# A change to a kernel

A Trainium2 kernel in raw Bass. Each change is traced through the code before it is run; then its result is given, and at the end why.

## The inputs

The reference program's inputs, by name, type and shape:

~~~text
x: float32 [32, 56, 256]
ctx_2048: float32 [32, 1500, 256]
g_xattn: float32 [1]
g_ffn: float32 [1]
L0_xattn_Wq: float32 [256, 256]
L0_xattn_Wk: float32 [256, 256]
L0_xattn_Wv: float32 [256, 256]
L0_ffn_W_gate: float32 [16, 256]
L0_ffn_W_qkv: float32 [768, 256]
~~~

## The kernel

This version passes the check below. Parts that the changes do not touch are left out, as marked.

~~~python
from contextlib import ExitStack
import concourse.bass as bass
from concourse import mybir
F32 = mybir.dt.float32
F32R = mybir.dt.float32r
F16 = mybir.dt.float16
BF16 = mybir.dt.bfloat16
ALU = mybir.AluOpType
ACT = mybir.ActivationFunctionType
AX = mybir.AxisListType
P = 128
B, N, D = 32, 56, 256
M = 1500
H, DH = 32, 8
FH, FD = 16, 16
TILES = 12
MT = M // TILES
PAIRS = B // 2
HALF = 64
IC = D // P
G = 8
TRI = (H + 2) // 3
VW = DH + 1
PAIR_TILES = 2 * TILES
AHEAD_P, AHEAD_T = 3, 5
VB = 6
LN_EPS, RMS_EPS = 1e-5, 1e-6
MASKED = -3.0e38
def gated_attention_kernel(nc, x, ctx_in, g_xattn, g_ffn, wq, wk, wv, w_gate, w_qkv, out):
    with ExitStack() as stack:
        def sb(name, shape, dt=F32):
            return stack.enter_context(nc.sbuf_tensor(name, shape, dt))
        def psum(name, shape):
            return stack.enter_context(nc.psum_tensor(name, shape, F32))
        def sem(name):
            return stack.enter_context(nc.semaphore(name))
        S = psum("S", [P, 4, 512])
        PV = psum("PV", [P, 512])
        Y = psum("Y", [P, 512])
        XC = psum("XC", [P, 512])
        XK = psum("XK", [P, 512])
# ... lines 42 to 63 left out
        CH = 4
# ... lines 65 to 93 left out
        kn3 = sb("kn3", [P, H])
        kr = sb("kr", [P, 2, H])
        kc = sb("kc", [P, 2, H, DH])
        khat = sb("khat", [P, H, DH])
        kp = sb("kp", [P, 2, G, 2, 32], F16)
        kt = sb("kt", [P, G, P], F16)
        q_bd = sb("q_bd", [P, 2, G, 4, N], F16)
        prob = sb("prob", [P, 2, H * N])
        pvs = sb("pvs", [P, 504])
        rden = sb("rden", [P, H])
        rdg = sb("rdg", [P, H])
        att = sb("att", [P, H, DH])
        xn2 = sb("xn2", [P, D])
        xt2 = sb("xt2", [P, IC, P])
        qt2 = sb("qt2", [P, 2, P])
        gmax = sb("gmax", [P, 1])
        gdif = sb("gdif", [P, FH])
        gexp = sb("gexp", [P, FH])
        gsum = sb("gsum", [P, 1])
# ... lines 113 to 137 left out
        q_tr, q_te, q_mm, q_cp, q_sqd, q_msd, q_lnd, q_r0, q_hat, q_hi, q_lo, q_t4, q_done = map(sem, (
            "q_tr", "q_te", "q_mm", "q_cp", "q_sqd", "q_msd", "q_lnd", "q_r0", "q_hat", "q_hi", "q_lo", "q_t4",
            "q_done"))
        ctx_loaded = [sem("ctx_loaded0"), sem("ctx_loaded1")]
        t1_done, cth_ready, ctl_ready, proj_done, sq_done, ms_done, me_done, kln_done, r0_done = map(sem, (
            "t1_done", "cth_ready", "ctl_ready", "proj_done", "sq_done", "ms_done", "me_done", "kln_done",
            "r0_done"))
        newton, khat_done, hi_done, lo_done, t2_done, kt_ready = map(sem, (
            "newton", "khat_done", "hi_done", "lo_done", "t2_done", "kt_ready"))
        y_free = sem("y_free")
        sca_done, scb_done, expa_done, expb_done, qbd_ready = map(sem, (
            "sca_done", "scb_done", "expa_done", "expb_done", "qbd_ready"))
        pv_done, pvs_ready, sel_done, pv_free, den_done, rdg_done, x1_done = map(sem, (
            "pv_done", "pvs_ready", "sel_done", "pv_free", "den_done", "rdg_done", "x1_done"))
        f_xn, f_t1, f_xt, f_proj, f_gate, f_qt = map(sem, (
            "f_xn", "f_t1", "f_xt", "f_proj", "f_gate", "f_qt"))
        f_gdif, f_gexp, f_kv, f_rep, f_t2, f_kst, f_ksb, f_vsb, f_att, f_smax, f_sdif, f_exp = map(sem, (
            "f_gdif", "f_gexp", "f_kv", "f_rep", "f_t2", "f_kst", "f_ksb", "f_vsb", "f_att", "f_smax", "f_sdif",
            "f_exp"))
        f_t3, f_pt, f_y, f_ry, f_out, f_stored = map(sem, ("f_t3", "f_pt", "f_y", "f_ry", "f_out", "f_stored"))
        def ffn_store(sp):
            with sp.Fori(0, PAIRS) as t:
                sp.wait_ge(f_out, t + 1)
                for j in range(2):
                    sp.dma_start(out[bass.ds(t * 2 + j, 1)].rearrange("o n d -> (o n) d"),
                                 xs[HALF * j:HALF * j + N, bass.ds(t, 1)].rearrange("p o d -> p (o d)")
                                 ).then_inc(f_stored, 16)
            sp.wait_ge(f_stored, 16 * B)
        def ffn_gpsimd(pool):
            with pool.Fori(0, PAIRS) as t:
                pool.wait_ge(f_kst, t + 1)
                nc.gpsimd.tensor_tensor(
                    ks_bd[:], ks_t[:].rearrange("p (j o k) -> p j o k", j=2, o=1)[:, :, :, 0:N]
                    .broadcast_to((P, 2, 8, N)),
                    mask8[:].rearrange("p (j h o) -> p j h o", j=1, o=1).broadcast_to((P, 2, 8, N)), ALU.mult
                ).then_inc(f_ksb, 1)
        def norm_estimate(act, which):
            act.wait_ge(ln_ve, which + 1)
            nc.scalar.activation(vln[:, which], ve[:, which], ACT.Ln).then_inc(ln_ln, 1)
            act.wait_ge(ln_ln, which + 1)
            nc.scalar.activation(rst[:, which], vln[:, which], ACT.Exp, scale=-0.5).then_inc(ln_r0, 1)
        def newton_step(dve, y, arg, tmp, base):
            nc.vector.tensor_tensor(tmp, y, y, ALU.mult).then_inc(nw, 1)
            dve.wait_ge(nw, base + 1)
            nc.vector.scalar_tensor_tensor(tmp, tmp, -0.5, arg, ALU.mult, ALU.mult).then_inc(nw, 1)
            dve.wait_ge(nw, base + 2)
            nc.vector.scalar_tensor_tensor(y, tmp, 1.5, y, ALU.add, ALU.mult).then_inc(nw, 1)
            dve.wait_ge(nw, base + 3)
        def layer_norm(dve, which, nw_base):
            for t in range(PAIRS):
                nc.vector.bn_stats(stats[:, which, t], xs[:, t]).then_inc(ln_stat, 1)
            for t in range(PAIRS):
                dve.wait_ge(ln_stat, which * PAIRS + t + 1)
                nc.vector.bn_aggr(mv[:, which, t], stats[:, which, t]).then_inc(ln_agg, 1)
            dve.wait_ge(ln_agg, (which + 1) * PAIRS)
            nc.vector.tensor_scalar(ve[:, which], mv[:, which, :, 1], LN_EPS, None, ALU.add).then_inc(ln_ve, 1)
            dve.wait_ge(ln_r0, which + 1)
            newton_step(dve, rst[:, which], ve[:, which], nt[:, 0:PAIRS], nw_base)
        def normed(dst, which, t):
            tile = bass.ds(t, 1)
            return nc.vector.tensor_scalar(
                dst, xs[:, tile].rearrange("p o d -> p (o d)"), mv[:, which, tile, 0], rst[:, which, tile],
                ALU.subtract, ALU.mult)
        def ffn_scalar(act):
            norm_estimate(act, 1)
            with act.Fori(0, PAIRS) as t:
                act.wait_ge(f_t1, t + 1)
                nc.scalar.copy(xt2[:], x_ctx).then_inc(f_xt, 1)
                act.wait_ge(f_proj, t + 1)
                nc.scalar.copy(qt2[:], XK[:, 0:256].rearrange("p (c m) -> p c m", c=2)).then_inc(f_qt, 1)
                act.wait_ge(f_gdif, t + 1)
                nc.scalar.activation(gexp[:], gdif[:], ACT.Exp).then_inc(f_gexp, 1)
                act.wait_ge(f_t2, t + 1)
                nc.scalar.copy(ks_t[:], XC[:, 256:384]).then_inc(f_kst, 1)
                act.wait_ge(f_sdif, t + 1)
                nc.scalar.activation(pr[:, :, 0:N], sdif[:], ACT.Exp, scale=FD ** -0.5).then_inc(f_exp, 1)
                act.wait_ge(f_t3, t + 1)
                nc.scalar.copy(pt[:].rearrange("p (a h) q -> p a (h q)", a=2), S[:, 2:4]).then_inc(f_pt, 1)
        def ffn_vector(dve):
            dve.wait_ge(x1_done, B)
            layer_norm(dve, 1, 3 + 3 * CH)
            with dve.Fori(0, PAIRS) as t:
                row = xs[:, bass.ds(t, 1)].rearrange("p o d -> p (o d)")
                normed(xn2[:], 1, t).then_inc(f_xn, 1)
                logits = XK[:, 256:256 + FH]
                dve.wait_ge(f_proj, t + 1)
                dve.wait_ge(f_qt, t + 1)
                nc.vector.tensor_reduce(gmax[:], logits, AX.X, ALU.max).then_inc(f_gate, 1)
                dve.wait_ge(f_gate, t * 8 + 1)
                nc.vector.tensor_scalar(gdif[:], logits, gmax[:], None, ALU.subtract).then_inc(f_gdif, 1)
                nc.vector.scalar_tensor_tensor(gkey[:], logits, gmax[:], first[:], ALU.is_equal, ALU.mult
                                               ).then_inc(f_gate, 1)
                dve.wait_ge(f_gate, t * 8 + 2)
                nc.vector.tensor_reduce(gkmax[:], gkey[:], AX.X, ALU.max).then_inc(f_gate, 1)
                dve.wait_ge(f_gate, t * 8 + 3)
                nc.vector.tensor_scalar(pick[:], gkey[:], gkmax[:], None, ALU.is_equal).then_inc(f_gate, 1)
                dve.wait_ge(f_gate, t * 8 + 4)
                nc.vector.tensor_tensor(kvm[:], Y[:].rearrange("p (e h d) -> p e h d", e=2, h=FH),
                                        pick[:].rearrange("p (e h o) -> p e h o", e=1, o=1)
                                        .broadcast_to((P, 2, FH, FD)), ALU.mult).then_inc(f_gate, 1)
                dve.wait_ge(f_gate, t * 8 + 5)
                nc.vector.tensor_reduce(kvs[:], kvm[:].rearrange("p e h d -> p e d h"), AX.X, ALU.add
                                        ).then_inc(f_kv, 1)
                dve.wait_ge(f_kv, t + 1)
                nc.vector.tensor_copy(ks_rep[:], kvs[:, 0:1].broadcast_to((P, 8, FD))).then_inc(f_rep, 1)
                dve.wait_ge(f_gexp, t + 1)
                nc.vector.tensor_reduce(gsum[:], gexp[:], AX.X, ALU.add).then_inc(f_gate, 1)
                dve.wait_ge(f_gate, t * 8 + 6)
                nc.vector.reciprocal(top1[:], gsum[:]).then_inc(f_gate, 1)
                dve.wait_ge(f_gate, t * 8 + 7)
                nc.vector.tensor_scalar(vsh[:], kvs[:, 1], top1[:], None, ALU.mult).then_inc(f_gate, 1)
                dve.wait_ge(f_gate, t * 8 + 8)
                for j in range(2):
                    for h in range(2):
                        tail = nc.vector.tensor_copy(vs_bd[HALF * h:HALF * h + HALF, j, h, 0:FD],
                                                     vsh[HALF * j:HALF * j + HALF])
                tail.then_inc(f_vsb, 1)
                scores = S[:, 0:2, 0:8 * N].rearrange("p c (h k) -> p c h k", h=8)
                dve.wait_ge(f_att, t + 1)
                nc.vector.tensor_reduce(smax[:].rearrange("p (c h) -> p c h", c=2), scores, AX.X, ALU.max
                                        ).then_inc(f_smax, 1)
                dve.wait_ge(f_smax, t + 1)
                nc.vector.tensor_tensor(sdif[:].rearrange("p (c h) k -> p c h k", c=2), scores,
                                        smax[:].rearrange("p (c h o) -> p c h o", c=2, o=1)
                                        .broadcast_to((P, 2, 8, N)), ALU.subtract).then_inc(f_sdif, 1)
                got = PV[:, 0:FH * (FD + 1)].rearrange("p (h c) -> p h c", c=FD + 1)
                dve.wait_ge(f_y, t + 1)
                nc.vector.reciprocal(ry[:], got[:, :, FD]).then_inc(f_ry, 1)
                dve.wait_ge(f_ry, t * 3 + 1)
                nc.vector.tensor_scalar(ry[:], ry[:], tg[:, 1:2], None, ALU.mult).then_inc(f_ry, 1)
                dve.wait_ge(f_ry, t * 3 + 2)
                nc.vector.tensor_tensor(yo[:], got[:, :, 0:FD], ry[:].rearrange("p (h o) -> p h o", o=1)
                                        .broadcast_to((P, FH, FD)), ALU.mult).then_inc(f_ry, 1)
                dve.wait_ge(f_ry, t * 3 + 3)
                nc.vector.tensor_tensor(row, row, yo[:].rearrange("p h d -> p (h d)"), ALU.add).then_inc(f_out, 1)
        def ffn_tensor(pe):
            pe.wait_ge(kt_ready, B * TILES + 1)
            pe.wait_ge(x1_done, B)
            with pe.Fori(0, PAIRS) as t:
                pe.wait_ge(f_xn, t + 1)
                for c in range(IC):
                    tail = nc.tensor.transpose(x_ctx[:, c], xn2[:, c * P:c * P + P], ident[:])
                tail.then_inc(f_t1, 1)
                pe.wait_ge(f_xt, t + 1)
                for c in range(IC):
                    nc.tensor.matmul(XK[:, 256:256 + FH], xt2[:, c], wg_t[:, c], start=(c == 0),
                                     stop=(c == IC - 1))
                for o in range(2):
                    for c in range(IC):
                        nc.tensor.matmul(XK[:, o * P:o * P + P], wqkv_t[:, c, o * P:o * P + P], xt2[:, c],
                                         start=(c == 0), stop=(c == IC - 1))
                for c in range(IC):
                    tail = nc.tensor.matmul(Y[:], xt2[:, c], wqkv_t[:, c, D:3 * D], start=(c == 0),
                                            stop=(c == IC - 1))
                tail.then_inc(f_proj, 1)
                pe.wait_ge(f_rep, t + 1)
                nc.tensor.transpose(XC[:, 256:384], ks_rep[:].rearrange("p h d -> p (h d)"), ident[:]
                                    ).then_inc(f_t2, 1)
                pe.wait_ge(f_qt, t + 1)
                pe.wait_ge(f_ksb, t + 1)
                for c in range(2):
                    for j in range(2):
                        dst = S[HALF * j:HALF * j + HALF, c, 0:8 * N]
                        nc.tensor.matmul(dst, qt2[:, c, HALF * j:HALF * j + HALF],
                                         ks_bd[:, j].rearrange("p h k -> p (h k)"), start=True, stop=False)
                        tail = nc.tensor.matmul(dst, causal[:], spread[:].rearrange("p h k -> p (h k)"),
                                                start=False, stop=True)
                tail.then_inc(f_att, 1)
                pe.wait_ge(f_exp, t + 1)
                for h in range(8):
                    tail = nc.tensor.transpose(S[:, 2 + h // 4, (h % 4) * P:(h % 4 + 1) * P],
                                               pr[:, 2 * h:2 * h + 2].rearrange("p a k -> p (a k)"), ident[:])
                tail.then_inc(f_t3, 1)
                pe.wait_ge(f_pt, t + 1)
                pe.wait_ge(f_vsb, t + 1)
                for h in range(8):
                    for j in range(2):
                        tail = nc.tensor.matmul(
                            PV[HALF * j:HALF * j + HALF, h * 2 * (FD + 1):(h + 1) * 2 * (FD + 1)],
                            pt[:, h, HALF * j:HALF * j + HALF], vs_bd[:, j].rearrange("p h d -> p (h d)"),
                            start=True, stop=True)
                tail.then_inc(f_y, 1)
        block = stack.enter_context(nc.Block())
        N_LOADS = 9
        @block.sync
        def _(sp):
            sp.wait_ge(s_mem, 1)
            for j in range(2):
                sp.dma_start(xs[HALF * j:HALF * j + N], x.rearrange("(p j) n d -> j n p d", j=2)[j]).then_inc(s_ld, 16)
            sp.dma_start(wn_q[:], wq.rearrange("(r p) i -> p r i", p=P)).then_inc(s_ld, 16)
            sp.dma_start(wn_kv[:, 0], wk.rearrange("(r p) i -> p r i", p=P)).then_inc(s_ld, 16)
            sp.dma_start(wn_kv[:, 1], wv.rearrange("(r p) i -> p r i", p=P)).then_inc(s_ld, 16)
            sp.dma_start(wn_qkv[:], w_qkv.rearrange("(r p) i -> p r i", p=P)).then_inc(s_ld, 16)
            sp.dma_start(wn_g[:], w_gate).then_inc(s_ld, 16)
            sp.dma_start(gates[:, 0:1], g_xattn.rearrange("(o a) -> o a", o=1).broadcast_to((P, 1))).then_inc(s_ld, 16)
            sp.dma_start(gates[:, 1:2], g_ffn.rearrange("(o a) -> o a", o=1).broadcast_to((P, 1))).then_inc(s_ld, 16)
            rows = ctx_in.rearrange("b (p t) d -> b p t d", t=TILES)
            for b in range(2):
                sp.dma_start(cx[0:MT, b], rows[b]).then_inc(ctx_loaded[b], 16)
            with sp.Fori(0, PAIRS - 1) as pair:
                for b in range(2):
                    sp.wait_ge(t1_done, pair * PAIR_TILES + TILES * (b + 1))
                    sp.dma_start(cx[0:MT, b], rows[bass.ds(pair * 2 + (2 + b), 1)].rearrange("o p t d -> (o p) t d")
                                 ).then_inc(ctx_loaded[b], 16)
            sp.wait_ge(t1_done, B * TILES - TILES)
            sp.dma_start(cx[0:MT, 0], rows[0]).then_inc(ctx_loaded[0], 16)
            ffn_store(sp)
        @block.gpsimd
        def _(pool):
            nc.gpsimd.memset(c_eps[:], RMS_EPS)
            nc.gpsimd.memset(c_half[:], -0.5)
            nc.gpsimd.memset(c_three[:], 1.5)
            nc.gpsimd.memset(ident[:], 0.0).then_inc(s_id, 1)
            pool.wait_ge(s_id, 1)
            nc.gpsimd.affine_select(out=ident[:], in_=ident[:], compare_op=ALU.not_equal, fill=1.0, base=0,
                                    pattern=[[-1, P]], channel_multiplier=1).then_inc(s_id, 1)
            nc.gpsimd.memset(causal[:], 0.0).then_inc(s_id, 1)
            pool.wait_ge(s_id, 3)
            nc.gpsimd.affine_select(out=causal[:], in_=causal[:], compare_op=ALU.is_ge, fill=MASKED, base=0,
                                    pattern=[[1, HALF]], channel_multiplier=-1).then_inc(s_id, 1)
            def build_q(par, pair):
                src = q_t[:, :, bass.ds(pair, 1), HALF * par:HALF * par + N]
                nc.gpsimd.tensor_tensor(
                    q_bd[:, par], src.rearrange("p g o n -> p g o n").broadcast_to((P, G, 4, N)),
                    mask_q[:].rearrange("p (o h) n -> p o h n", o=1).broadcast_to((P, G, 4, N)),
                    ALU.mult).then_inc(qbd_ready, 1)
            def keys_rsqrt(T, k):
                pool.wait_ge(ms_done, T + 1)
                nc.gpsimd.tensor_tensor(kme[:, k % 2], kms[:, k % 2], c_eps[:], ALU.add).then_inc(me_done, 1)
                pool.wait_ge(me_done, T + 1)
                pool.wait_ge(r0_done, T + 1)
                nc.gpsimd.tensor_tensor(kmh[:], kme[:, k % 2], c_half[:], ALU.mult)
                nc.gpsimd.tensor_tensor(kn1[:], kr0[:, k % 2], kr0[:, k % 2], ALU.mult).then_inc(newton, 1)
                pool.wait_ge(newton, T * 4 + 1)
                nc.gpsimd.tensor_tensor(kn2[:], kn1[:], kmh[:], ALU.mult).then_inc(newton, 1)
                pool.wait_ge(newton, T * 4 + 2)
                nc.gpsimd.tensor_tensor(kn3[:], kn2[:], c_three[:], ALU.add).then_inc(newton, 1)
                pool.wait_ge(newton, T * 4 + 3)
                nc.gpsimd.tensor_tensor(kr[:, k % 2], kn3[:], kr0[:, k % 2], ALU.mult).then_inc(newton, 1)
            pool.wait_ge(s_const, 1)
            pool.wait_ge(q_done, CH)
            build_q(0, 0)
            for k in range(AHEAD_P):
                keys_rsqrt(k, k)
            with pool.Fori(0, PAIRS) as pair:
                T0 = pool.snap(pair * PAIR_TILES)
                for par in range(2):
                    for i in range(TILES):
                        t = par * TILES + i
                        keys_rsqrt(T0 + (t + 3), t + 3)
                        if i == 2:
                            build_q(1 - par, pair + par)
            ffn_gpsimd(pool)
        @block.scalar
        def _(act):
            act.wait_ge(s_ld, 16 * N_LOADS)
            nc.scalar.activation(tg[:], gates[:], ACT.Tanh).then_inc(s_tanh, 1)
            nc.scalar.preload_act_table_set("natural_log_exp_and_others")
            act.wait_ge(s_wt, 1)
            nc.scalar.copy(wq_t[:].rearrange("p c (r o) -> p c r o", r=2),
                           S[:, 2].rearrange("p (c r o) -> p c r o", c=IC, r=2)).then_inc(s_wc, 1)
            for n, bank in enumerate((S[:, 3], Y, XK)):
                nc.scalar.copy(wqkv_t[:, :, n * 256:n * 256 + 256].rearrange("p c (r o) -> p c r o", r=2),
                               bank[:].rearrange("p (c r o) -> p c r o", c=IC, r=2)).then_inc(s_wc, 1)
            nc.scalar.copy(wg_t[:], XC[:, 0:IC * FH].rearrange("p (c o) -> p c o", c=IC)).then_inc(s_wc, 1)
            norm_estimate(act, 0)
            with act.Fori(0, CH) as c:
                act.wait_ge(q_tr, c + 1)
                nc.scalar.copy(xn_t[:].rearrange("p (a u) c m -> p a (u c m)", a=2), S[:, 0:2]).then_inc(q_te, 1)
                act.wait_ge(q_mm, c + 1)
                nc.scalar.activation(q_sq[:].rearrange("p (a h) d -> p a (h d)", a=2), S[:, 2:4], ACT.Square,
                                     scale=DH ** -0.5).then_inc(q_sqd, 1)
                nc.scalar.copy(q_sb[:].rearrange("p (a h) d -> p a (h d)", a=2), S[:, 2:4]).then_inc(q_cp, 1)
                act.wait_ge(q_msd, c + 1)
                nc.scalar.activation(q_ln[:], q_ms[:], ACT.Ln).then_inc(q_lnd, 1)
                act.wait_ge(q_lnd, c + 1)
                nc.scalar.activation(q_r[:], q_ln[:], ACT.Exp, scale=-0.5).then_inc(q_r0, 1)
            def drain_projection(T, k):
                act.wait_ge(proj_done, T + 1)
                nc.scalar.copy(v9[:, k % VB, 0:H * VW].rearrange("p (h c) -> p h c", c=VW)[:, :, 0:DH],
                               Y[:, 256:512].rearrange("p (h d) -> p h d", d=DH))
                y_keys = Y[:, 0:256].rearrange("p (h d) -> p h d", d=DH)
                nc.scalar.activation(ksq[:, k % 2], y_keys, ACT.Square, scale=DH ** -0.5).then_inc(sq_done, 1)
                if k >= 2:
                    act.wait_ge(khat_done, T - 1)
                nc.scalar.copy(kc[:, k % 2], y_keys).then_inc(y_free, 1)
            def context_hi(T, k):
                act.wait_ge(t1_done, T + 1)
                nc.scalar.copy(cth[:, k % 2], x_ctx).then_inc(cth_ready, 1)
            def keys_estimate(T, k):
                act.wait_ge(me_done, T + 1)
                nc.scalar.activation(kln[:, k % 2], kme[:, k % 2], ACT.Ln).then_inc(kln_done, 1)
                act.wait_ge(kln_done, T + 1)
                nc.scalar.activation(kr0[:, k % 2], kln[:, k % 2], ACT.Exp, scale=-0.5).then_inc(r0_done, 1)
            def exps(T, k, half, scores, done):
                act.wait_ge(scores, T + 1)
                dst = prob[0:MT, k % 2, half * 896:half * 896 + 896].rearrange("p (a n) -> p a n", a=2)
                nc.scalar.activation(dst, S[0:MT, 2 * half:2 * half + 2, 0:448], ACT.Exp,
                                     scale=DH ** -0.5).then_inc(done, 1)
            act.wait_ge(q_cp, CH)
            nc.scalar.copy(kln[:, 0], q_ln[:, 0:H]).then_inc(expa_done, 1)
            nc.scalar.copy(kln[:, 1], q_ln[:, 0:H]).then_inc(expb_done, 1)
            context_hi(0, 0)
            for k in range(AHEAD_P):
                context_hi(k + 1, k + 1)
                drain_projection(k, k)
                keys_estimate(k, k)
            context_hi(4, 4)
            with act.Fori(0, PAIRS) as pair:
                T0 = act.snap(pair * PAIR_TILES)
                for par in range(2):
                    for i in range(TILES):
                        t = par * TILES + i
                        T = T0 + t
                        if i < TILES - 1:
                            drain_projection(T + 3, t + 3)
                            exps(T, t, 0, sca_done, expa_done)
                            context_hi(T + 5, t + 5)
                            keys_estimate(T + 3, t + 3)
                            exps(T, t, 1, scb_done, expb_done)
                        else:
                            exps(T, t, 0, sca_done, expa_done)
                            exps(T, t, 1, scb_done, expb_done)
                            act.wait_ge(pv_done, pair * 2 + (par + 1))
                            nc.scalar.copy(pvs[:], PV[:, 0:504]).then_inc(pvs_ready, 1)
                            drain_projection(T + 3, t + 3)
                            context_hi(T + 5, t + 5)
                            keys_estimate(T + 3, t + 3)
            ffn_scalar(act)
        @block.vector
        def _(dve):
            nc.vector.memset(xs[:], 0.0)
            nc.vector.memset(cx[96:P], 0.0).then_inc(s_mem, 1)
            nc.vector.memset(v9[:], 1.0)
            nc.vector.memset(q_t[:, :, PAIRS], 0.0)
            nc.vector.memset(pr[:], 0.0)
            nc.vector.memset(vs_bd[:], 0.0).then_inc(s_vz, 1)
# ... lines 475 to 507 left out
            with dve.Fori(0, CH) as c:
# ... lines 509 to 512 left out
                dve.wait_ge(q_hat, c * 3 + 1)
                nc.vector.tensor_scalar(q_ms[:], q_ms[:], RMS_EPS, None, ALU.add).then_inc(q_msd, 1)
                dve.wait_ge(q_r0, c + 1)
                newton_step(dve, q_r[:], q_ms[:], nt[:], c * 3 + 3)
                dve.wait_ge(q_cp, c + 1)
                nc.vector.tensor_tensor(q_sb[:], q_sb[:], q_r[:].rearrange("p (h o) -> p h o", o=1)
                                        .broadcast_to((P, CH * H, DH)), ALU.mult).then_inc(q_hat, 1)
                dve.wait_ge(q_hat, c * 3 + 2)
                hat = q_sb[:].rearrange("p (g o h) d -> p g o (h d)", o=1, h=4).broadcast_to((P, CH * G, 2, 32))
# ... lines 522 to 529 left out
                tail.then_inc(q_done, 1)
            def context_lo(T, k):
                dve.wait_ge(cth_ready, T + 1)
                nc.vector.tensor_tensor(ctl[:, k % 2], x_ctx, cth[:, k % 2].bitcast(F32), ALU.subtract
                                        ).then_inc(ctl_ready, 1)
            def keys_ms(T, k):
                dve.wait_ge(sq_done, T + 1)
                nc.vector.tensor_reduce(kms[:, k % 2], ksq[:, k % 2], AX.X, ALU.add).then_inc(ms_done, 1)
            def keys_norm(T, k):
                dve.wait_ge(newton, T * 4 + 4)
                nc.vector.tensor_tensor(khat[:], kc[:, k % 2],
                                        kr[:, k % 2].rearrange("p (h o) -> p h o", o=1).broadcast_to((P, H, DH)),
                                        ALU.mult).then_inc(khat_done, 1)
            hat = khat[:].rearrange("p (g h) d -> p g (h d)", h=4)
            def keys_hi(T, k):
                dve.wait_ge(khat_done, T + 1)
                nc.vector.tensor_copy(kp[:, k % 2, :, 0], hat).then_inc(hi_done, 1)
            def keys_lo(T, k):
                dve.wait_ge(hi_done, T + 1)
                nc.vector.tensor_tensor(kp[:, k % 2, :, 1], hat, kp[:, k % 2, :, 0], ALU.subtract
                                        ).then_inc(lo_done, 1)
            def keys_spread(T, k):
                dve.wait_ge(t2_done, T + 1)
                for odd in range(2):
                    for dst in range(2):
                        tail = nc.vector.tensor_copy(
                            kt[HALF * dst:HALF * dst + HALF].rearrange("p (c o) m -> p c o m", o=2)[:, :, odd],
                            x_key[HALF * odd:HALF * odd + HALF])
                tail.then_inc(kt_ready, 1)
            def normalise(par, pair):
                rows = slice(HALF * par, HALF * par + N)
                got = PV[rows, 0:H * VW].rearrange("p (h c) -> p h c", c=VW)
                n = pair * 2 + (par + 1)
                dve.wait_ge(sel_done, n)
                nc.vector.reciprocal(rden[rows], got[:, :, DH]).then_inc(den_done, 1)
                dve.wait_ge(den_done, n)
                nc.vector.tensor_scalar(rdg[rows], rden[rows], tg[rows, 0:1], None, ALU.mult).then_inc(rdg_done, 1)
                dve.wait_ge(rdg_done, n)
                nc.vector.tensor_tensor(att[rows], got[:, :, 0:DH], rdg[rows].rearrange("p (h o) -> p h o", o=1)
                                        .broadcast_to((N, H, DH)), ALU.mult).then_inc(pv_free, 1)
                dve.wait_ge(pv_free, n + 1)
                row = xs[rows, bass.ds(pair, 1)].rearrange("p o d -> p (o d)")
                nc.vector.tensor_tensor(row, row, att[rows].rearrange("p h d -> p (h d)"), ALU.add
                                        ).then_inc(x1_done, 1)
            dve.wait_ge(q_done, CH)
            nc.vector.memset(PV[:], 1.0).then_inc(pv_free, 1)
            dve.wait_ge(s_tanh, 1)
            context_lo(0, 0)
            context_lo(1, 1)
            for k in range(AHEAD_P):
                keys_ms(k, k)
                context_lo(k + 2, k + 2)
                if k < 2:
                    keys_norm(k, k)
                    keys_hi(k, k)
                    keys_lo(k, k)
            keys_spread(0, 0)
            with dve.Fori(0, PAIRS) as pair:
                T0 = dve.snap(pair * PAIR_TILES)
                for par in range(2):
                    for i in range(TILES):
                        t = par * TILES + i
                        T = T0 + t
                        last = i == TILES - 1
                        if not last:
                            keys_ms(T + 3, t + 3)
                        keys_spread(T + 1, t + 1)
                        keys_norm(T + 2, t + 2)
                        if not last:
                            context_lo(T + 5, t + 5)
                        keys_hi(T + 2, t + 2)
                        keys_lo(T + 2, t + 2)
                        if last:
                            keys_ms(T + 3, t + 3)
                            context_lo(T + 5, t + 5)
                            normalise(par, pair)
            ffn_vector(dve)
        @block.tensor
        def _(pe):
            pe.wait_ge(s_id, 4)
            pe.wait_ge(s_ld, 16 * N_LOADS)
            for w in range(2):
                for c in range(IC):
                    for r in range(2):
                        nc.tensor.transpose(S[:, w, (c * 2 + r) * P:(c * 2 + r + 1) * P],
# ... lines 615 to 628 left out
            with pe.Fori(0, CH) as c:
# ... lines 630 to 644 left out
                        tail = nc.tensor.transpose(bank[:].bitcast(F16)[:, g * P:g * P + P],
                                                   q4[:, u, g].rearrange("p a r -> p (a r)"), ident16[:])
                tail.then_inc(q_t4, 1)
                pe.wait_ge(q_done, c + 1)
            def context_transpose(T, k):
                tile = k % TILES
                for c in range(IC):
                    tail = nc.tensor.transpose(x_ctx[:, c], cx[:, (k // TILES) % 2, tile, c * P:c * P + P], ident[:])
                tail.then_inc(t1_done, 1)
            def project(k, part):
                steps = [(a, w, c) for a, w in ((cth, w_hi), (cth, w_lo), (ctl, w_hi)) for c in range(IC)]
                for n, (a, w, c) in list(enumerate(steps))[3 * part:3 * part + 3]:
                    tail = nc.tensor.matmul(Y[:], a[:, k % 2, c], w[:, c].rearrange("p e h d -> p (e h d)"),
                                            start=(n == 0), stop=(n == len(steps) - 1))
                if part:
                    tail.then_inc(proj_done, 1)
            def key_transpose(T, k):
                for c in range(4):
                    tail = nc.tensor.transpose(x_key[:, c], kp[:, k % 2, 2 * c:2 * c + 2].rearrange(
                        "p g a r -> p (g a r)"), ident16[:])
                tail.then_inc(t2_done, 1)
            def score(par, half, done):
                for g in range(4 * half, 4 * half + 4):
                    tail = nc.tensor.matmul(S[:, g // 2, (g % 2) * 4 * N:(g % 2 + 1) * 4 * N], kt[:, g],
                                            q_bd[:, par, g].rearrange("p h n -> p (h n)"), start=True, stop=True)
                tail.then_inc(done, 1)
            def weigh(k, done=None):
                tile = k % TILES
                for j in range(TRI):
                    quad, slot = j % 4, j // 4
                    n = min(3 * N, H * N - 3 * N * j)
                    tail = nc.tensor.matmul(PV[32 * quad:32 * quad + 32, slot * 3 * N:slot * 3 * N + n],
                                            v9[0:MT, k % VB, j * 3 * VW:j * 3 * VW + 32],
                                            prob[0:MT, k % 2, j * 3 * N:j * 3 * N + n],
                                            start=(tile == 0 and slot == 0), stop=(tile == TILES - 1),
                                            skip_group_check=True)
                if done is not None:
                    tail.then_inc(done, 1)
            def select(par):
                for slot in range(3):
                    for a in range(3):
                        dst = PV[HALF * par:HALF * par + N, 0:36 * VW].rearrange("p (s i a c) -> p s a i c", s=3, i=4,
                                                                                a=3)[:, slot, a]
                        tail = nc.tensor.matmul(
                            dst, pvs[:, slot * 3 * N + a * N:slot * 3 * N + a * N + N],
                            ident[:].rearrange("p (i r) -> p i r", r=32)[:, :, a * VW:a * VW + VW],
                            start=True, stop=True)
                tail.then_inc(sel_done, 1)
            pe.wait_ge(ctx_loaded[0], 16)
            context_transpose(0, 0)
            for k in range(AHEAD_P):
                pe.wait_ge(ctl_ready, k + 1)
                context_transpose(k + 1, k + 1)
                if k > 0:
                    pe.wait_ge(y_free, k)
                project(k, 0)
                project(k, 1)
            pe.wait_ge(ctl_ready, 4)
            context_transpose(4, 4)
            pe.wait_ge(lo_done, 1)
            key_transpose(0, 0)
            with pe.Fori(0, PAIRS) as pair:
                T0 = pe.snap(pair * PAIR_TILES)
                for par in range(2):
                    for i in range(TILES):
                        t = par * TILES + i
                        T = T0 + t
                        last = i == TILES - 1
                        if not last:
                            pe.wait_ge(y_free, T + 3)
                            project(t + 3, 0)
                            project(t + 3, 1)
                        if i == 0:
                            pe.wait_ge(qbd_ready, pair * 2 + (par + 1))
                        pe.wait_ge(kt_ready, T + 1)
                        pe.wait_ge(expa_done, T + 1)
                        score(par, 0, sca_done)
                        pe.wait_ge(expb_done, T + 1)
                        score(par, 1, scb_done)
                        if i == TILES - AHEAD_T:
                            pe.wait_ge(ctx_loaded[1 - par], (pair + (1 + par)) * 16)
                        if not last:
                            pe.wait_ge(ctl_ready, T + 5)
                            context_transpose(T + 5, t + 5)
                        pe.wait_ge(lo_done, T + 2)
                        key_transpose(T + 1, t + 1)
                        if i == 1:
                            pe.wait_ge(pv_free, pair * 2 + (par + 1))
                        if i > 0:
                            weigh(t - 1)
                        if last:
                            pe.wait_ge(y_free, T + 3)
                            project(t + 3, 0)
                            pe.wait_ge(expa_done, T + 2)
                            pe.wait_ge(expb_done, T + 2)
                            weigh(t, pv_done)
                            project(t + 3, 1)
                            pe.wait_ge(ctl_ready, T + 5)
                            context_transpose(T + 5, t + 5)
                            pe.wait_ge(pvs_ready, pair * 2 + (par + 1))
                            select(par)
            ffn_tensor(pe)
_INS = ["x", "ctx_2048", "g_xattn", "g_ffn", "L0_xattn_Wq", "L0_xattn_Wk", "L0_xattn_Wv", "L0_ffn_W_gate",
        "L0_ffn_W_qkv"]
def kernel(**inputs):
    import numpy as _np
    import concourse.bacc as _bacc
    from concourse import mybir as _mybir
    from concourse.bass_utils import run_bass_kernel_spmd as _run
    nc = _bacc.Bacc("TRN2", target_bir_lowering=False, num_devices=1)
    arrays, args = {}, []
    for name in _INS:
        a = _np.ascontiguousarray(inputs[name])
        arrays[f"in_{name}_dram"] = a
        args.append(nc.dram_tensor(f"in_{name}_dram", a.shape, _mybir.dt.from_np(a.dtype), kind="ExternalInput").ap())
    args.append(nc.dram_tensor("out_0_dram", (B, N, D), _mybir.dt.float32, kind="ExternalOutput").ap())
# ... lines 761 to 764 left out
~~~

## The check

Each version is built for the chip and then run in the instruction-level simulator with its race detector on. The run must end, and the outputs must be finite and agree with the reference within bounds. A version can fail by a data race, a semaphore race, a deadlock, NaN or inf, wrong values, a read of memory that it has not written, or a refusal by the build. The simulator fills memory that was never written with NaN and refuses most reads of bytes that still belong to an earlier tile. The race detector takes semaphore waits and drains, with what follows from them, as order. Queue order serves between TensorE's matmuls and transposes, except in the row-tile case below; on another engine it does not order a compute instruction's write after an earlier compute instruction's read, whatever the distance. It also counts as data races, when nothing orders them, two engines on one PSUM bank and 32-partition quadrant, reads included; two matmuls from different row tiles of one tiling mode into one bank and quadrant; and two Pool instructions in which different Q7 cores both read or both write the same 16 partitions, the cores being counted from each operand's start partition. A wait on an engine's compute instruction covers its earlier compute instructions. Most reads of SBUF or PSUM bytes last written under another tensor's name are refused, padding included.

## Change 1, to the kernel above

~~~diff
--- before.py
+++ after.py
@@ -100,6 +100,7 @@
         q_bd = sb("q_bd", [P, 2, G, 4, N], F16)
         prob = sb("prob", [P, 2, H * N])
         pvs = sb("pvs", [P, 504])
+        got = sb("got", [P, H * VW])
         rden = sb("rden", [P, H])
         rdg = sb("rdg", [P, H])
         att = sb("att", [P, H, DH])
@@ -149,6 +150,7 @@
             "sca_done", "scb_done", "expa_done", "expb_done", "qbd_ready"))
         pv_done, pvs_ready, sel_done, pv_free, den_done, rdg_done, x1_done = map(sem, (
             "pv_done", "pvs_ready", "sel_done", "pv_free", "den_done", "rdg_done", "x1_done"))
+        att_done = sem("att_done")
         f_xn, f_t1, f_xt, f_proj, f_gate, f_qt = map(sem, (
             "f_xn", "f_t1", "f_xt", "f_proj", "f_gate", "f_qt"))
         f_gdif, f_gexp, f_kv, f_rep, f_t2, f_kst, f_ksb, f_vsb, f_att, f_smax, f_sdif, f_exp = map(sem, (
@@ -377,16 +379,15 @@
             pool.wait_ge(s_const, 1)
             pool.wait_ge(q_done, CH)
             build_q(0, 0)
-            for k in range(AHEAD_P):
+            for k in range(AHEAD_P + 1):
                 keys_rsqrt(k, k)
             with pool.Fori(0, PAIRS) as pair:
                 T0 = pool.snap(pair * PAIR_TILES)
-                for par in range(2):
-                    for i in range(TILES):
-                        t = par * TILES + i
-                        keys_rsqrt(T0 + (t + 3), t + 3)
-                        if i == 2:
-                            build_q(1 - par, pair + par)
+                for k in range(1, PAIR_TILES + 1):
+                    keys_rsqrt(T0 + (k + AHEAD_P), k + AHEAD_P)
+                    if k % TILES == 2:
+                        par = k // TILES
+                        build_q(1 - par, pair + par)
             ffn_gpsimd(pool)
         @block.scalar
         def _(act):
@@ -443,26 +444,24 @@
                 drain_projection(k, k)
                 keys_estimate(k, k)
             context_hi(4, 4)
+            def act_step(T, k, pair):
+                drain_projection(T + 3, k + 3)
+                if k and k % TILES == 0:
+                    act.wait_ge(pv_done, pair * 2 + k // TILES)
+                    nc.scalar.copy(pvs[:], PV[:, 0:504]).then_inc(pvs_ready, 1)
+                exps(T, k, 0, sca_done, expa_done)
+                context_hi(T + 5, k + 5)
+                exps(T, k, 1, scb_done, expb_done)
+                keys_estimate(T + 3, k + 3)
+                if k and k % TILES == 0:
+                    rows = slice(HALF * (k // TILES - 1), HALF * (k // TILES - 1) + N)
+                    act.wait_ge(sel_done, pair * 2 + k // TILES)
+                    nc.scalar.copy(got[rows], PV[rows, 0:H * VW]).then_inc(pv_free, 1)
+            act_step(0, 0, 0)
             with act.Fori(0, PAIRS) as pair:
                 T0 = act.snap(pair * PAIR_TILES)
-                for par in range(2):
-                    for i in range(TILES):
-                        t = par * TILES + i
-                        T = T0 + t
-                        if i < TILES - 1:
-                            drain_projection(T + 3, t + 3)
-                            exps(T, t, 0, sca_done, expa_done)
-                            context_hi(T + 5, t + 5)
-                            keys_estimate(T + 3, t + 3)
-                            exps(T, t, 1, scb_done, expb_done)
-                        else:
-                            exps(T, t, 0, sca_done, expa_done)
-                            exps(T, t, 1, scb_done, expb_done)
-                            act.wait_ge(pv_done, pair * 2 + (par + 1))
-                            nc.scalar.copy(pvs[:], PV[:, 0:504]).then_inc(pvs_ready, 1)
-                            drain_projection(T + 3, t + 3)
-                            context_hi(T + 5, t + 5)
-                            keys_estimate(T + 3, t + 3)
+                for k in range(1, PAIR_TILES + 1):
+                    act_step(T0 + k, k, pair)
             ffn_scalar(act)
         @block.vector
         def _(dve):
@@ -558,19 +557,28 @@
                 tail.then_inc(kt_ready, 1)
             def normalise(par, pair):
                 rows = slice(HALF * par, HALF * par + N)
-                got = PV[rows, 0:H * VW].rearrange("p (h c) -> p h c", c=VW)
+                sums = got[rows].rearrange("p (h c) -> p h c", c=VW)
                 n = pair * 2 + (par + 1)
-                dve.wait_ge(sel_done, n)
-                nc.vector.reciprocal(rden[rows], got[:, :, DH]).then_inc(den_done, 1)
+                dve.wait_ge(pv_free, n + 1)
+                nc.vector.reciprocal(rden[rows], sums[:, :, DH]).then_inc(den_done, 1)
                 dve.wait_ge(den_done, n)
                 nc.vector.tensor_scalar(rdg[rows], rden[rows], tg[rows, 0:1], None, ALU.mult).then_inc(rdg_done, 1)
                 dve.wait_ge(rdg_done, n)
-                nc.vector.tensor_tensor(att[rows], got[:, :, 0:DH], rdg[rows].rearrange("p (h o) -> p h o", o=1)
-                                        .broadcast_to((N, H, DH)), ALU.mult).then_inc(pv_free, 1)
-                dve.wait_ge(pv_free, n + 1)
+                nc.vector.tensor_tensor(att[rows], sums[:, :, 0:DH], rdg[rows].rearrange("p (h o) -> p h o", o=1)
+                                        .broadcast_to((N, H, DH)), ALU.mult).then_inc(att_done, 1)
+                dve.wait_ge(att_done, n)
                 row = xs[rows, bass.ds(pair, 1)].rearrange("p o d -> p (o d)")
                 nc.vector.tensor_tensor(row, row, att[rows].rearrange("p h d -> p (h d)"), ALU.add
                                         ).then_inc(x1_done, 1)
+            def dve_step(T, k, pair):
+                keys_ms(T + 3, k + 3)
+                keys_spread(T + 1, k + 1)
+                keys_norm(T + 2, k + 2)
+                context_lo(T + 5, k + 5)
+                keys_hi(T + 2, k + 2)
+                keys_lo(T + 2, k + 2)
+                if k and k % TILES == 0:
+                    normalise(k // TILES - 1, pair)
             dve.wait_ge(q_done, CH)
             nc.vector.memset(PV[:], 1.0).then_inc(pv_free, 1)
             dve.wait_ge(s_tanh, 1)
@@ -584,25 +592,11 @@
                     keys_hi(k, k)
                     keys_lo(k, k)
             keys_spread(0, 0)
+            dve_step(0, 0, 0)
             with dve.Fori(0, PAIRS) as pair:
                 T0 = dve.snap(pair * PAIR_TILES)
-                for par in range(2):
-                    for i in range(TILES):
-                        t = par * TILES + i
-                        T = T0 + t
-                        last = i == TILES - 1
-                        if not last:
-                            keys_ms(T + 3, t + 3)
-                        keys_spread(T + 1, t + 1)
-                        keys_norm(T + 2, t + 2)
-                        if not last:
-                            context_lo(T + 5, t + 5)
-                        keys_hi(T + 2, t + 2)
-                        keys_lo(T + 2, t + 2)
-                        if last:
-                            keys_ms(T + 3, t + 3)
-                            context_lo(T + 5, t + 5)
-                            normalise(par, pair)
+                for k in range(1, PAIR_TILES + 1):
+                    dve_step(T0 + k, k, pair)
             ffn_vector(dve)
         @block.tensor
         def _(pe):
@@ -651,13 +645,12 @@
                 for c in range(IC):
                     tail = nc.tensor.transpose(x_ctx[:, c], cx[:, (k // TILES) % 2, tile, c * P:c * P + P], ident[:])
                 tail.then_inc(t1_done, 1)
-            def project(k, part):
+            def project(k):
                 steps = [(a, w, c) for a, w in ((cth, w_hi), (cth, w_lo), (ctl, w_hi)) for c in range(IC)]
-                for n, (a, w, c) in list(enumerate(steps))[3 * part:3 * part + 3]:
+                for n, (a, w, c) in enumerate(steps):
                     tail = nc.tensor.matmul(Y[:], a[:, k % 2, c], w[:, c].rearrange("p e h d -> p (e h d)"),
                                             start=(n == 0), stop=(n == len(steps) - 1))
-                if part:
-                    tail.then_inc(proj_done, 1)
+                tail.then_inc(proj_done, 1)
             def key_transpose(T, k):
                 for c in range(4):
                     tail = nc.tensor.transpose(x_key[:, c], kp[:, k % 2, 2 * c:2 * c + 2].rearrange(
@@ -668,7 +661,7 @@
                     tail = nc.tensor.matmul(S[:, g // 2, (g % 2) * 4 * N:(g % 2 + 1) * 4 * N], kt[:, g],
                                             q_bd[:, par, g].rearrange("p h n -> p (h n)"), start=True, stop=True)
                 tail.then_inc(done, 1)
-            def weigh(k, done=None):
+            def weigh(k):
                 tile = k % TILES
                 for j in range(TRI):
                     quad, slot = j % 4, j // 4
@@ -678,8 +671,8 @@
                                             prob[0:MT, k % 2, j * 3 * N:j * 3 * N + n],
                                             start=(tile == 0 and slot == 0), stop=(tile == TILES - 1),
                                             skip_group_check=True)
-                if done is not None:
-                    tail.then_inc(done, 1)
+                if tile == TILES - 1:
+                    tail.then_inc(pv_done, 1)
             def select(par):
                 for slot in range(3):
                     for a in range(3):
@@ -697,52 +690,44 @@
                 context_transpose(k + 1, k + 1)
                 if k > 0:
                     pe.wait_ge(y_free, k)
-                project(k, 0)
-                project(k, 1)
+                project(k)
             pe.wait_ge(ctl_ready, 4)
             context_transpose(4, 4)
             pe.wait_ge(lo_done, 1)
             key_transpose(0, 0)
+            def pe_step(T, k, pair):
+                par = (k // TILES) % 2
+                ends = k > 0 and k % TILES == 0
+                pe.wait_ge(y_free, T + 3)
+                project(k + 3)
+                if ends:
+                    pe.wait_ge(expb_done, T + 1)
+                    weigh(k - 1)
+                if k % TILES == 0:
+                    pe.wait_ge(qbd_ready, pair * 2 + (k // TILES + 1))
+                pe.wait_ge(kt_ready, T + 1)
+                pe.wait_ge(expa_done, T + 1)
+                score(par, 0, sca_done)
+                pe.wait_ge(expb_done, T + 1)
+                score(par, 1, scb_done)
+                if (k + AHEAD_T) % TILES == 0:
+                    pe.wait_ge(ctx_loaded[1 - par], (pair + (1 + par)) * 16)
+                pe.wait_ge(ctl_ready, T + 5)
+                context_transpose(T + 5, k + 5)
+                if ends:
+                    pe.wait_ge(pvs_ready, pair * 2 + k // TILES)
+                    select(k // TILES - 1)
+                pe.wait_ge(lo_done, T + 2)
+                key_transpose(T + 1, k + 1)
+                if k % TILES == 1:
+                    pe.wait_ge(pv_free, pair * 2 + (k // TILES + 1))
+                if k > 0 and not ends:
+                    weigh(k - 1)
+            pe_step(0, 0, 0)
             with pe.Fori(0, PAIRS) as pair:
                 T0 = pe.snap(pair * PAIR_TILES)
-                for par in range(2):
-                    for i in range(TILES):
-                        t = par * TILES + i
-                        T = T0 + t
-                        last = i == TILES - 1
-                        if not last:
-                            pe.wait_ge(y_free, T + 3)
-                            project(t + 3, 0)
-                            project(t + 3, 1)
-                        if i == 0:
-                            pe.wait_ge(qbd_ready, pair * 2 + (par + 1))
-                        pe.wait_ge(kt_ready, T + 1)
-                        pe.wait_ge(expa_done, T + 1)
-                        score(par, 0, sca_done)
-                        pe.wait_ge(expb_done, T + 1)
-                        score(par, 1, scb_done)
-                        if i == TILES - AHEAD_T:
-                            pe.wait_ge(ctx_loaded[1 - par], (pair + (1 + par)) * 16)
-                        if not last:
-                            pe.wait_ge(ctl_ready, T + 5)
-                            context_transpose(T + 5, t + 5)
-                        pe.wait_ge(lo_done, T + 2)
-                        key_transpose(T + 1, t + 1)
-                        if i == 1:
-                            pe.wait_ge(pv_free, pair * 2 + (par + 1))
-                        if i > 0:
-                            weigh(t - 1)
-                        if last:
-                            pe.wait_ge(y_free, T + 3)
-                            project(t + 3, 0)
-                            pe.wait_ge(expa_done, T + 2)
-                            pe.wait_ge(expb_done, T + 2)
-                            weigh(t, pv_done)
-                            project(t + 3, 1)
-                            pe.wait_ge(ctl_ready, T + 5)
-                            context_transpose(T + 5, t + 5)
-                            pe.wait_ge(pvs_ready, pair * 2 + (par + 1))
-                            select(par)
+                for k in range(1, PAIR_TILES + 1):
+                    pe_step(T0 + k, k, pair)
             ffn_tensor(pe)
 _INS = ["x", "ctx_2048", "g_xattn", "g_ffn", "L0_xattn_Wq", "L0_xattn_Wk", "L0_xattn_Wv", "L0_ffn_W_gate",
         "L0_ffn_W_qkv"]
~~~

### Trace

1. Hunks in order.
- New SBUF tensor `got` [P, 288] fp32, 1152 bytes per partition.
- New semaphore `att_done`.
- Pool: the prologue runs k = 0..3. The loop runs k = 1..24 with `keys_rsqrt(T0 + (k + AHEAD_P), ...)`, and `build_q` at k = 2 and 14.
- ACT: `act_step` for T = 0, then k = 1..24. It now copies PV to `got` and increments `pv_free`.
- DVE: `normalise` reads `got` and counts on `att_done`. `dve_step` is uniform.
- PE: `project` is whole. `weigh` increments `pv_done` itself at tile 11. `pe_step` does the last weigh and the select of a half one step later.

2. Tile coverage. `T0 = pair * 24`, k = 1..24, plus step 0, gives T = 0..384 on PE, ACT and DVE. Pool covers tiles 0..3, then 4..387 (360 + 27). ACT's last `keys_estimate(T + 3)` is tile 387, waiting `me_done` 388, and Pool's tile 387 supplies it. Pool's `r0_done` 388 comes from that same estimate. DVE's last `keys_ms` is 387, from `sq_done` 388, which `drain_projection(387)` gives after `project(387)`. The counts meet.

3. Does the extra step 384 read missing data? `score(par...)` has par = (24 // 12) % 2 = 0 and waits `qbd_ready` 15*2 + 3 = 33. Builds number 1 + 2*16 = 33. The last is `build_q(0, 16)`, on the slice that `memset(q_t[:, :, PAIRS], 0.0)` fills. `context_transpose(389, 29)` reads buffer 0, tile 5. The wait at k = 19 was (15 + 2)*16 = 272, and loads of buffer 0 are 1 + 15 + 1 = 17, so 272. Its prob is never weighed. All of it is finite and supplied.

4. Index parity at the back edge. k = 24 uses v9 slot 27 % 6 = 3, prob 0 and cth slot 29 % 2 = 1. The next trip's k = 1 uses v9 slot 4, prob 1, cth slot 0 and context tile 6. `weigh(k - 1)` at k = 1 is weigh(0): tile 0, prob 0, v9 slot 0, where T0 (a multiple of 24) put them. At k = 24 it is weigh(23), tile 11, so `pv_done` increments. Over 16 pairs that is 32, matching `pair * 2 + k // TILES`.

5. Could the half boundary deadlock? Take T = 12. PE waits `y_free` 15 (drain of tile 14, ACT step 11), then `project(15)`. It waits `expb_done` 13; with the one seed increment this is `exps(11, 1)`, ACT step 11. It weighs 11 and raises `pv_done` 1. ACT step 12 drains 15 (`proj_done` 16 is met; `khat_done` 14 is `keys_norm(13)` in DVE step 11), waits `pv_done` 1, and copies pvs. PE meanwhile needs `kt_ready` 13 (spread 12, DVE step 11), `qbd_ready` 2 (Pool k = 2), and `ctl_ready` 17 (lo 16, DVE step 11). Then comes `pvs_ready` 1, which ACT raised before it needed score 12. Select runs. ACT's waits follow: `sca_done` 13, `t1_done` 18, `scb_done` 13, `me_done` 16, `sel_done` 1. `me_done` 16 needs only DVE's first instruction of step 12. No cycle.

6. DVE in step 12: `keys_spread(13)` needs `t2_done` 14. PE's `key_transpose(13)` comes after select and waits `lo_done` 14, which is DVE step 11. `keys_norm(14)` needs newton 60, from Pool's tile 14, whose estimate ACT made in step 11. `normalise(0, 0)` waits `pv_free` 2, ACT's copy. This closes too.

7. Is PV ever touched by two engines? ACT reads all of PV after `pv_done`; PE's next PV write is select, after `pvs_ready`. ACT reads `PV[rows, 0:H * VW]` after `sel_done`; PE's next PV write is `weigh(12)` at k = 13 behind `pv_free` pair*2 + 2. The DVE memset gives 1 and the first copy 2, so the number is exact. For k = 25, meaning k = 1 of pair 1, the wait is 3, after copies at k = 12 and 24. DVE no longer touches PV inside the loop.

8. `pv_free` now has increments from DVE and ACT. Can a wait be met by either? The memset's increment satisfies PE's first wait of 1. ACT's first increment follows `sel_done` 1, which follows that wait. The values arrive in one possible order, so no semaphore race.

9. `got`: ACT writes 56 rows at start 0 or 64, fp32, PSUM to SBUF, legal. DVE reads the same rows after `pv_free` n + 1. Rewriting comes 24 tiles later; ACT by then has waited `khat_done` values from later DVE steps, which cover the reads. `att` is read by the add after `att_done` n, one increment per half. Its next write follows many `t2_done` waits that rest on later `lo_done`.

10. Other buffers under the new order.
- prob: `exps(T, 0)` overwrites tile T-2, weighed in PE step T-1, covered by `sca_done` T+1.
- v9: drain of T+3 overwrites T-3, weighed in step T-2, covered by `proj_done`.
- ksq: drain of T+3 overwrites what `keys_ms(T+1)` read; ACT passed `me_done` T+3 at the end of step T-1, although the estimate now follows the second exps.
- khat: `keys_norm(T+2)` follows `t2_done` T+2, hence `lo_done` T+2, hence `keys_lo(T+1)`.
- kr: Pool's tile T+3 follows `ms_done` T+4, after `keys_norm(T+1)`.
- kt: spread T+1 follows key_transpose T+1, after score T.
- cth and ctl: `context_hi(T+5)` waits `t1_done` T+6, after `project(T+3)` and `ctl_ready` T+5.
- q_bd: `build_q(1, pair)` follows tile T0+5's `ms_done`, hence project in step T0+2, after score T0-1.

11. Hand-over to the last phase. PE waits `kt_ready` 385, one short of the new final 386. What does 386 protect? x_key, read by `keys_spread(385)`. The first FFN write waits `f_xn`, a later DVE instruction, covering it. Writes of XK, Y and S come after `f_xt`, which covers ACT's drain of 387 and exps of 384. PV was last read by ACT, also before `f_xt`. `x1_done` reaches 32.

12. The definitions of `v9` and `q_t` are left out, so the full SBUF sum cannot be formed; growth is 1152 bytes. `select` still follows the group's last weigh and precedes the next `start`, so the written-bits are handled as before: the next weigh's slot-0 matmuls clear all four quadrants.

13. Weighing: every count, the boundary cycle and the extra tile closed. The riskiest new access is ACT's read of PV into `got` beside PE's next weigh; `pe.wait_ge(pv_free, pair * 2 + (k // TILES + 1))` closes it. The residual doubt is the unseen allocations. The forecast is a pass.

Verdict before the run: it passes the check (chance of passing: 88 in 100).

### Result

The version passed the check.

## Why change 1 passed

A near version failed with a data race:

~~~text
RaceCondition: Single-core race (core 0)
READ(prob) without proper synchronization with prior op WRITE(prob) which is Activation instruction #142, but this READ is only synchronized with Activation instructions through #141.
Prior Instruction I-1047 : ACT Activation wait:S[sca_done]>=R[Activation_tmp_963] out=[dt.float32@prob_set+1792:[[3584, 125], [1, 896]]] in=[dt.float32@S_set:[[2048, 125], [512, 2], [1, 448]], 0, 0.3535533905932738, 0] func=ActivationFunctionType.Exp  update:S[expa_done]++1
[cut]
~~~

From that version to this one:

~~~diff
--- before.py
+++ after.py
@@ -702,4 +702,5 @@
                 project(k + 3)
                 if ends:
+                    pe.wait_ge(expb_done, T + 1)
                     weigh(k - 1)
                 if k % TILES == 0:
~~~

At a half boundary, `pe_step` moves the half's last `weigh(k - 1)` ahead of the scores, so the `expb_done` wait between score halves comes too late for it. The placement is kept right by `pe.wait_ge(expb_done, T + 1)` directly before that weigh.

At T = 12 the value is 13. One seed increment plus `exps` of tiles 0 to 11 gives 13, so the wait covers the second half of tile 11. The check's rule that a wait on an engine's compute instruction covers its earlier compute instructions brings in the first half too.

The near version lacks that line. Its PE then holds only `y_free` 15, the drain of tile 14, which `act_step` issues just before `exps` of tile 11. The message fits: `prob_set+1792` is slot 1, the slot of an odd tile. The write is the one updating `expa_done`, and the read is synchronized only through the Activation instruction before it. The pair is likely `exps(T, k, 0, ...)` of tile 11 against `weigh(11)`; the reader is cut from the message.

The old kernel guarded this weigh with `expa_done` and `expb_done` at `T + 2`, in the step of the tile itself. The rule comes from the check and the message: a cross-engine read needs a semaphore that covers the write.

On a chip. No chip run of this version is shown, and a pass in the simulator leaves that open.

The trace in hindsight. The forecast was right. Step 5 decided it: it recounted `expb_done` 13 with the seed and tied it to `exps(11, 1)` before the weigh, though as part of a deadlock search. Step 13 ranked the PV read into `got` as riskiest, while the near run broke on `prob`.

One statement is false. Step 7: "ACT reads all of PV"; the copy reads `PV[:, 0:504]`, 504 of 512 columns. The other counts hold on recount, among them 33 builds of `q_bd`, 272 for `ctx_loaded[0]`, newton 60 and 386 for `kt_ready`.

Step 12 left space open because allocations are unprinted; the pass settles that the build fits.

To carry over. When a software-pipelined kernel moves a consumer ahead of the waits that used to precede it, recount, seed increments included, which producer instruction the remaining wait covers for exactly the tile being read.
